# A change to a kernel

A Trainium2 kernel in raw Bass. Each change is traced through the code before it is run; then its result is given, and at the end why.

## The inputs

The reference program's inputs, by name, type and shape:

~~~text
x: float32 [2, 1024, 256]
ctx_1024: float32 [2, 64, 256]
mask_Bx1x1xS2_ff0: float32 [2, 1, 1, 64]
L0_attn_fwd_norm: float32 [256]
L0_attn_fwd_inproj: float32 [1024, 256]
L0_attn_fwd_convw: float32 [512, 4]
L0_attn_fwd_convb: float32 [512]
L0_attn_fwd_xproj: float32 [96, 512]
L0_attn_fwd_dtw: float32 [512, 64]
L0_attn_fwd_dtb: float32 [512]
L0_attn_fwd_Alog: float32 [512, 16]
L0_attn_fwd_Dp: float32 [512]
L0_attn_fwd_outproj: float32 [256, 512]
L0_attn_bwd_norm: float32 [256]
L0_attn_bwd_inproj: float32 [1024, 256]
L0_attn_bwd_convw: float32 [512, 4]
L0_attn_bwd_convb: float32 [512]
L0_attn_bwd_xproj: float32 [96, 512]
L0_attn_bwd_dtw: float32 [512, 64]
L0_attn_bwd_dtb: float32 [512]
L0_attn_bwd_Alog: float32 [512, 16]
L0_attn_bwd_Dp: float32 [512]
L0_attn_bwd_outproj: float32 [256, 512]
L0_attn_normf: float32 [256]
L0_xattn_Wq: float32 [256, 256]
L0_xattn_Wk: float32 [256, 256]
L0_xattn_Wv: float32 [256, 256]
L0_xattn_Wo: float32 [256, 256]
L0_ffn_ln1_g: float32 [256]
L0_ffn_ln1_b: float32 [256]
L0_ffn_ln2_g: float32 [256]
L0_ffn_ln2_b: float32 [256]
L0_ffn_w_qkv: float32 [256, 768]
L0_ffn_w_o: float32 [256, 256]
L0_ffn_w_gate: float32 [256, 8]
L0_ffn_w1: float32 [8, 256, 1024]
L0_ffn_b1: float32 [8, 1024]
L0_ffn_w2: float32 [8, 1024, 256]
L0_ffn_b2: float32 [8, 256]
L1_attn_norm_w: float32 [256]
L1_attn_in_proj_w: float32 [1024, 256]
L1_attn_conv_w: float32 [512, 1, 4]
L1_attn_conv_b: float32 [512]
L1_attn_x_proj_w: float32 [48, 512]
L1_attn_dt_proj_w: float32 [512, 16]
L1_attn_dt_proj_b: float32 [512]
L1_attn_A_log: float32 [512, 16]
L1_attn_D: float32 [512]
L1_attn_out_proj_w: float32 [256, 512]
L1_xattn_Wq: float32 [256, 256]
L1_xattn_bq: float32 [256]
L1_xattn_Wk: float32 [256, 256]
L1_xattn_bk: float32 [256]
L1_xattn_Wv: float32 [256, 256]
L1_xattn_bv: float32 [256]
L1_xattn_Wo: float32 [256, 256]
L1_xattn_bo: float32 [256]
L1_ffn_cn_w1: float32 [256, 256]
L1_ffn_cn_b1: float32 [256]
L1_ffn_cn_w2: float32 [256, 128]
L1_ffn_cn_b2: float32 [128]
L1_ffn_cn_w3: float32 [128, 64]
L1_ffn_cn_b3: float32 [64]
L1_ffn_cn_w4: float32 [64, 1]
L1_ffn_cn_b4: float32 [1]
L1_ffn_gc_w1: float32 [256, 128]
L1_ffn_gc_b1: float32 [128]
L1_ffn_gc_w2: float32 [128, 64]
L1_ffn_gc_b2: float32 [64]
L1_ffn_gc_w3: float32 [64, 1]
L1_ffn_gc_b3: float32 [1]
L1_ffn_adaptive_range: float32 [1]
~~~

## The kernel

This version passes the check below. Parts that the changes do not touch are left out, as marked.

~~~python
from contextlib import ExitStack
import concourse.bass as bass
from concourse import mybir
F32 = mybir.dt.float32
BF16 = mybir.dt.bfloat16
ACT = mybir.ActivationFunctionType
ALU = mybir.AluOpType
AX = mybir.AxisListType
P = 128
B, S, D = 2, 1024, 256
T = B * S
KD = D // P
CH = 512
NCH = T // CH
BCH = S // CH
EI = 512
EB = EI // P
NS = 16
# ... lines 19 to 21 left out
EPS = 1e-5
class Core:
    def __init__(self, nc, ctx, dram):
        self.nc, self.ctx, self.dram = nc, ctx, dram
# ... lines 26 to 29 left out
class Scope:
# ... lines 31 to 45 left out
        for sem in self.sems:
            core.nc.gpsimd.sem_clear(sem)
        core.cleared += self.sems
    def sb(self, name, shape, dt=F32):
        return self.stack.enter_context(self.core.nc.sbuf_tensor(self.tag + name, shape, dt))
    def psum(self, name, shape, dt=F32):
        return self.stack.enter_context(self.core.nc.psum_tensor(self.tag + name, shape, dt))
    def sem(self, name):
        self.sems.append(self.core.nc.alloc_semaphore(self.tag + name))
        return self.sems[-1]
# ... lines 56 to 62 left out
def start(core, consts):
    nc = core.nc
    with core.scope() as s:
        ident, ones = consts["ident"], consts["ones"]
# ... lines 67 to 87 left out
def norm(core, consts, src, dst, center, weight=None, bias=None, add_to=None, prefetch=()):
    with core.scope() as s:
        psum = s.psum("stat", [P, 2 * NCH, CH])
# ... lines 91 to 131 left out
        def _(dve):
# ... lines 133 to 139 left out
            for c in range(NCH):
# ... lines 141 to 156 left out
                if add_to is not None:
# ... lines 158 to 160 left out
        def _(act):
# ... lines 162 to 166 left out
            for c in range(NCH):
                act.wait_ge(var_ready, c + 1)
                act.activation(rstd[:, c, :], psum[:, c + NCH, :], ACT.Ln, bias=consts["eps"][:, 0:1])\
                   .then_inc(log_ready, 1)
            for c in range(NCH):
                act.wait_ge(log_ready, c + 1)
# ... lines 173 to 179 stand in the diff
    return units - lent(units)
def mixers(core, consts, xn, res, x, runs, post, source=None):
    dram = core.dram
    CHUNKS = [(r, b, c) for r in range(len(runs)) for b in range(B) for c in range(BCH)]
    NC = len(CHUNKS)
    PER_RUN = B * BCH
    steps = runs[0][2]
    with core.scope() as s:
        w_in = s.sb("w_in", [P, KD, 2 * EI])
        w_x = s.sb("w_x", [P, EB, XD])
        w_dt = s.sb("w_dt", [steps, EI])
        w_out = s.sb("w_out", [P, EB, D])
        taps = s.sb("taps", [P, EB * TAPS, P])
        cols = [s.sb(f"cols{r}", [P, 3, EB]) for r in range(len(runs))]
        a_neg = [s.sb(f"a_neg{r}", [P, EB * NS]) for r in range(len(runs))]
        in_x_loaded, in_z_loaded, x_loaded, dt_loaded, out_loaded, taps_loaded, small_loaded = (
            s.sem("in_x_loaded"), s.sem("in_z_loaded"), s.sem("x_loaded"), s.sem("dt_loaded"), s.sem("out_loaded"),
# ... lines 197 to 203 stand in the diff
        relu = pad[:, :, 0:CH]
        bc = s.sb("bc", [P, 2 * NS, CH])
        dbu = s.sb("dbu", [P, TERMS, CH])
        hc = s.sb("hc", [P, PRODUCTS, CH])
        y = [dx[:, p, 0:KD, :] for p in range(2)]
# ... lines 209 to 221 stand in the diff
        ln_log, rms_log, ln_rstd_ready, rms_rstd_ready = (s.sem("ln_log"), s.sem("rms_log"), s.sem("ln_rstd_ready"),
                                                          s.sem("rms_rstd_ready"))
        xn_ready, res_ready = s.sem("xn_ready"), s.sem("res_ready")
        work_ready = [s.sem("work_ready0"), s.sem("work_ready1")]
        work_free = [s.sem("work_free0"), s.sem("work_free1")]
        a_ready, x_scaled, z_scaled, front = s.sem("a_ready"), s.sem("x_scaled"), s.sem("z_scaled"), s.sem("front")
        u_ready, gate_ready, soft_step, soft_ready = (s.sem("u_ready"), s.sem("gate_ready"), s.sem("soft_step"),
                                                      s.sem("soft_ready"))
        dt_ready, dx_ready, stored = s.sem("dt_ready"), s.sem("dx_ready"), s.sem("stored")
# ... lines 231 to 267 stand in the diff
            r, b, c = CHUNKS[g]
            if not runs[r][3]:
                return t[:, k, (b * BCH + c) * CH:(b * BCH + c + 1) * CH]
            at = b * BCH + BCH - 1 - c
            return t[:, k, at * CH:(at + 1) * CH][:, ::-1]
        @block.sync
        def _(sp):
            def reload(w, tile_part, key, loaded):
                sp.wait_ge(work_ready[w % 2], w // 2 + 1)
                sp.dma_start(tile_part, key).then_inc(loaded, 16)
            def store_rows(g):
                w = tile["rows", g, 0]
                sp.wait_ge(work_free[w % 2], w // 2 + 1)
# ... lines 281 to 288 left out
            sp.dma_start(w_in[:, :, 0:EI], dram[f"{first}_in"][:, :, 0:EI]).then_inc(in_x_loaded, 16)
            sp.dma_start(taps[:], dram[f"{first}_taps"]).then_inc(taps_loaded, 16)
            for r, run in enumerate(runs):
                sp.dma_start(cols[r][:], dram[f"{run[0]}_cols"]).then_inc(small_loaded, 16)
                sp.dma_start(a_neg[r][:], dram[f"{run[0]}_alog"]).then_inc(small_loaded, 16)
            sp.dma_start(w_x[:], dram[f"{first}_x"]).then_inc(x_loaded, 16)
            sp.dma_start(w_dt[:], dram[f"{first}_dt"]).then_inc(dt_loaded, 16)
            sp.dma_start(w_in[:, :, EI:2 * EI], dram[f"{first}_in"][:, :, EI:2 * EI]).then_inc(in_z_loaded, 16)
            sp.dma_start(w_out[:], dram[f"{first}_out"]).then_inc(out_loaded, 16)
            store_rows(0)
            for n in range(0, NS, 2):
                spread(0, n)
            for g in range(NC):
                if g + 2 < NC and (g + 2) % PER_RUN == 0:
                    name = runs[CHUNKS[g + 2][0]][0]
# ... lines 304 to 316 stand in the diff
                if g + 1 < NC:
                    for n in range(0, NS, 2):
                        sp.wait_ge(product_ready, own((g + 1) * UNITS - NS + n + 2))
                        spread(g + 1, n)
        @block.tensor
        def _(pe):
            def mean(c):
                if source is not None:
# ... lines 325 to 347 left out
            def conv(g, m, j):
                w, source = tile["conv", g, m], tile["x", g, m]
# ... lines 350 to 356 left out
            def in_z(g, m, k):
                w = tile["gate", g, m]
                if k == 0:
                    pe.wait_ge(z_scaled, KD * (CHUNKS[g][0] + 1))
                    pe.wait_ge(work_free[w % 2], w // 2)
                mm = pe.matmul(bank(w), w_in[:, k, EI + m * P:EI + (m + 1) * P], tokens(xn, k, g),
                               start=(k == 0), stop=(k == KD - 1))
                if k == KD - 1:
                    mm.then_inc(work_ready[w % 2], 1)
            def rows(g, k):
                w = tile["rows", g, 0]
                if k == 0:
                    pe.wait_ge(x_loaded, 16 * (CHUNKS[g][0] + 1))
                    if g:
                        pe.wait_ge(u_ready, g)
                    else:
                        for source in (tile["conv", 0, EB - 2], tile["conv", 0, EB - 1]):
                            pe.wait_ge(work_free[source % 2], source // 2 + 1)
                    pe.wait_ge(work_free[w % 2], w // 2)
                mm = pe.matmul(bank(w)[0:XD], w_x[:, k, :], u[:, g % 2, k, :], start=(k == 0), stop=(k == EB - 1))
                if k == EB - 1:
                    mm.then_inc(work_ready[w % 2], 1)
            def steps_of(g, m):
                w, source = tile["dt", g, m], tile["rows", g, 0]
                if m == 0:
                    pe.wait_ge(dt_loaded, 16 * (CHUNKS[g][0] + 1))
                    pe.wait_ge(work_free[source % 2], source // 2 + 1)
                pe.wait_ge(work_free[w % 2], w // 2)
                pe.matmul(bank(w), w_dt[:, m * P:(m + 1) * P], xd[0:steps, :], start=True, stop=True)\
                  .then_inc(work_ready[w % 2], 1)
            def total(g, i):
# ... lines 388 to 402 stand in the diff
                    pe.wait_ge(out_loaded, 16 * (CHUNKS[g][0] + 1))
                    pe.wait_ge(y_ready, EB * (g + 1))
                    pe.wait_ge(work_free[w % 2], w // 2)
                mm = pe.matmul(bank(w), w_out[:, k, m * P:(m + 1) * P], dx[:, g % 2, k, :], start=(k == 0), stop=(k == EB - 1))
                if k == EB - 1:
                    mm.then_inc(work_ready[w % 2], 1)
            def var(g, k):
                w = tile["var", g, 0]
                if k == 0:
                    pe.wait_ge(squared, g + 1)
                    pe.wait_ge(work_free[w % 2], w // 2)
                mm = pe.matmul(bank(w), consts["ones"][:], square[g % 2][:, k, :], start=(k == 0), stop=(k == KD - 1))
                if k == KD - 1:
                    mm.then_inc(work_ready[w % 2], 1)
# ... lines 417 to 423 left out
            for m in range(EB):
                for j in range(TAPS):
                    conv(0, m, j)
            variance(1)
            mean(3)
            for k in range(EB):
                rows(0, k)
            for m in range(EB):
                steps_of(0, m)
# ... lines 433 to 438 stand in the diff
                for i in range(UNITS):
# ... lines 440 to 457 stand in the diff
            if post is not None:
                for k in range(KD):
                    var(NC - 1, k)
        @block.vector
        def _(dve):
            def scan(g, i):
                unit = g * UNITS + i
                begin = 0.0 if CHUNKS[g][2] == 0 else state[:, i:i + 1]
                if CHUNKS[g][2] and i == 0:
                    dve.wait_ge(kept, (g + 1) // 2 * (UNITS // 2))
                    dve.wait_ge(kept_lent, (g + 1) // 2 * sum(LENT))
# ... lines 469 to 477 stand in the diff
                dve.wait_ge(scanned, unit + 1)
                at = unit % SCANS
                if LENT[i - 1]:
                    dve.tensor_copy(state[:, i:i + 1], psum[:, at, CH - 1:CH]).then_inc(kept, 1)
                else:
                    dve.tensor_copy(state[:, i - 1:i + 1].unsqueeze(2), psum[:, at - 1:at + 1, CH - 1:CH]).then_inc(kept, 1)
            def weigh(unit):
                n = unit % NS
                dve.wait_ge(scanned, unit + 1)
                if unit % UNITS < NS:
                    dve.wait_ge(row_loaded[n // 2], 16 * (unit // UNITS + 1))
                if unit >= PRODUCTS:
# ... lines 490 to 501 stand in the diff
                                  ALU.subtract).then_inc(ln_centered, 1)
            def scale_xn(c):
                dve.wait_ge(rms_rstd_ready, c + 1)
                dve.tensor_tensor(xn[:, :, at(c)], res[:, :, at(c)],
                                  rms_rstd[c % 2].unsqueeze(1).to_broadcast([P, KD, CH]), ALU.mult).then_inc(xn_ready, 1)
            def add_res(g, m):
                if m == 0 and g < NCH:
                    dve.wait_ge(res_ready, KD * (g + 1))
                for other in (tile["out", g, 0], tile["out", g, 1]):
                    dve.wait_ge(work_ready[other % 2], other // 2 + 1)
                w = tile["out", g, m]
                dve.tensor_tensor(y[g % 2][:, m, :], bank(w), tokens(res, m, g), ALU.add).then_inc(work_free[w % 2], 1)
            def scale_y(g, m):
                dve.wait_ge(rstd_ready, g + 1)
                dve.scalar_tensor_tensor(out=y[g % 2][:, m, :], in0=y[g % 2][:, m, :], scalar=post[:, m:m + 1], in1=rstd[g % 2],
                                         op0=ALU.mult, op1=ALU.mult).then_inc(normed, 1)
            center(0)
            center(1)
            scale_xn(0)
# ... lines 521 to 531 stand in the diff
                    unit = g * UNITS + i
                    if g == 0 and i in (4, 8):
                        scale_xn(KD + i // 4 - 1)
                    scan(g, i)
                    if CHUNKS[g][2] + 1 < BCH and i % 2:
# ... lines 537 to 554 stand in the diff
                for m in range(KD):
                    scale_y(NC - 1, m)
        @block.scalar
        def _(act):
# ... lines 559 to 563 left out
            def rms_of(c):
# ... lines 565 to 567 left out
                act.activation(rms_rstd[c % 2], stat(c, 1), ACT.Ln, bias=consts["eps"][:, 1:2], scale=1.0 + EPS)\
                   .then_inc(rms_log, 1)
                act.wait_ge(rms_log, c + 1)
                act.activation(rms_rstd[c % 2], rms_rstd[c % 2], ACT.Exp, scale=-0.5).then_inc(rms_rstd_ready, 1)
            def ln_of(c):
                if c >= 2:
                    act.wait_ge(res_ready, KD * (c - 1))
                act.activation(ln_rstd[c % 2], stat(c, 1), ACT.Ln, bias=consts["eps"][:, 0:1]).then_inc(ln_log, 1)
                act.wait_ge(ln_log, c + 1)
                act.activation(ln_rstd[c % 2], ln_rstd[c % 2], ACT.Exp, scale=-0.5).then_inc(ln_rstd_ready, 1)
            def silu_conv(m):
                w = tile["conv", 0, m]
                act.wait_ge(work_ready[w % 2], w // 2 + 1)
                act.activation(u[:, 0, m, :], bank(w), ACT.Silu, bias=cols[0][:, 0, m:m + 1])\
                   .then_inc(work_free[w % 2], 1)
            def store_x(g, m):
                w = tile["x", g, m]
                if m == 0:
                    act.wait_ge(front, g + 1)
                act.wait_ge(work_ready[w % 2], w // 2 + 1)
                act.activation(pad[:, m, TAPS - 1:TAPS - 1 + CH], bank(w), ACT.Copy).then_inc(work_free[w % 2], 1)
# ... lines 589 to 595 stand in the diff
            def silu_u(g):
                for w in (tile["conv", g, EB - 2], tile["conv", g, EB - 1]):
                    act.wait_ge(work_free[w % 2], w // 2 + 1)
# ... lines 599 to 610 stand in the diff
                w = tile["rows", g, 0]
                if g:
                    act.wait_ge(stored, 16 * g)
                act.wait_ge(work_ready[w % 2], w // 2 + 1)
                act.activation(xd[:], bank(w)[0:XD], ACT.Copy).then_inc(work_free[w % 2], 1)
# ... lines 616 to 631 stand in the diff
                act.activation(square[g % 2], y[g % 2], ACT.Square).then_inc(squared, 1)
            def log_var(g):
                w = tile["var", g, 0]
                act.wait_ge(work_ready[w % 2], w // 2 + 1)
                act.activation(rstd[g % 2], bank(w), ACT.Ln, bias=consts["eps"][:, 0:1]).then_inc(work_free[w % 2], 1)
            def exp_var(g):
                w = tile["var", g, 0]
                act.wait_ge(work_free[w % 2], w // 2 + 1)
                act.activation(rstd[g % 2], rstd[g % 2], ACT.Exp, scale=-0.5).then_inc(rstd_ready, 1)
            def decay(g, i):
                unit = g * UNITS + i
                if i % NS == 0:
                    act.wait_ge(dt_ready, unit // NS + 1)
                if unit >= SCANS and LENT[(unit - SCANS) % UNITS]:
# ... lines 646 to 652 stand in the diff
            square_x(1)
            rms_of(0)
            ln_of(0)
            square_x(2)
            act.wait_ge(small_loaded, 32 * len(runs))
            for r in range(len(runs)):
                act.activation(a_neg[r][:], a_neg[r][:], ACT.Exp).then_inc(a_ready, 1)
            for r in range(len(runs)):
                act.wait_ge(a_ready, len(runs) + r)
                act.activation(a_neg[r][:], a_neg[r][:], ACT.Copy, scale=-1.0).then_inc(a_ready, 1)
# ... lines 663 to 671 left out
            for m in range(EB):
                store_steps(0, m)
# ... lines 674 to 677 left out
            act.wait_ge(a_ready, 2 * len(runs))
            for g in range(NC):
                for i in range(UNITS):
                    decay(g, i)
                    if g == 0 and i == 5:
                        rms_of(3)
# ... lines 684 to 711 stand in the diff
                square_y(NC - 1)
                log_var(NC - 1)
                exp_var(NC - 1)
        @block.gpsimd
        def _(pool):
            def scale_in(r, z, k):
                half = w_in[:, k, z * EI:(z + 1) * EI]
                pool.wait_ge((in_x_loaded, in_z_loaded)[z], 16 * (r + 1))
                pool.tensor_scalar(half, half, runs[r][1][:, k:k + 1], None, ALU.mult)\
                    .then_inc((x_scaled, z_scaled)[z], 1)
            def scale_res(c):
                pool.wait_ge(xn_ready, c + 1)
                pool.wait_ge(ln_rstd_ready, c + 1)
                for k in range(KD):
                    pool.tensor_tensor(res[:, k, at(c)], res[:, k, at(c)], ln_rstd[c % 2], ALU.mult).then_inc(res_ready, 1)
            def begin_pad(g):
                if g:
                    pool.wait_ge(dt_ready, EB * g)
                if CHUNKS[g][2] == 0:
                    pool.memset(pad[:, :, 0:TAPS - 1], 0.0).then_inc(front, 1)
# ... lines 732 to 739 stand in the diff
                elif g >= 2 and post is not None:
                    pool.wait_ge(normed, KD * (g - 1))
                elif g >= 2:
# ... lines 743 to 753 stand in the diff
                else:
                    w = tile["out", g, m]
                    pool.wait_ge(work_free[w % 2], w // 2 + 1)
                pool.tensor_tensor(tokens(x, m, g), tokens(x, m, g), y[g % 2][:, m, :], ALU.add).then_inc(x_added, 1)
            def term(g, i):
                unit = g * UNITS + i
                n = i % NS
                if n == 0:
                    pool.wait_ge(dx_ready, unit // NS + 1)
                if i < NS:
                    pool.wait_ge(row_loaded[n // 2], 16 * (g + 1))
                if unit >= TERMS:
                    pool.wait_ge(scanned, unit - TERMS + 1)
                pool.tensor_tensor(dbu[:, unit % TERMS, :], dx[:, g % 2, i // NS, :], bc[:, 2 * n, :], ALU.mult)\
                    .then_inc(dbu_ready, 1)
            def weigh_lent(unit):
                i = unit % UNITS
                pool.wait_ge(scanned, unit + 1)
# ... lines 772 to 784 stand in the diff
            for g in range(NC):
                for i in range(UNITS):
                    if g == 0 and i in (12, 18):
                        scale_res(KD + (i - 12) // 6)
# ... lines 789 to 812 stand in the diff
HD = D // H
SK = 64
QT = S // P
HB = P // HD
PAIRS = H // 2
def cross_attention(core, consts, name, x, causal):
    dram = core.dram
    with core.scope() as s:
        w = s.sb("w", [P, 4, KD, D])
        bias = s.sb("bias", [P, 3, KD])
# ... lines 823 to 842 left out
        SC, GB = 0, 4
# ... lines 844 to 896 left out
        def _(pe):
# ... lines 898 to 926 left out
            def var(c):
                if c < 2:
                    pe.wait_ge(squared, c + 1)
                    for k in range(KD):
                        mm = pe.matmul(stat_bank(c, 1), consts["ones"][:], square[:, c % 2, k, :],
                                       start=(k == 0), stop=(k == KD - 1))
                else:
                    pe.wait_ge(centered, c + 1)
                    pe.wait_ge(square_paired, c - 1)
                    mm = pe.matmul(stat_bank(c, 1), consts["ones"][:], pair[:, 1, :], start=True, stop=True)
                mm.then_inc(var_ready, 1)
# ... lines 938 to 950 left out
            def rows(c, i):
                b, n = c // BCH, c * TILES + i
                if i == 0:
                    pe.wait_ge(q_stored, KD * (c + 1))
                if n == 0:
                    pe.wait_ge(kd_ready, B * KD)
                    pe.wait_ge(k_stored, KD)
                    pe.wait_ge(vd_ready, B)
                if i < 2 and c:
                    pe.wait_ge(probs_ready, 4 * (c - 1) + 3 + i)
                if i >= 2:
                    pe.wait_ge(maxed, n - 1)
                late_here = causal and c % BCH == 0 and i == 0
                for hb in range(KD):
                    bank = banks[:, SC + 2 * (i % 2) + hb, :]
                    mm = pe.matmul(bank, q[:, hb, n * P:(n + 1) * P], kd[:, b, hb, :, :],
                                   start=True, stop=causal and not late_here)
                    if late_here:
                        pe.wait_ge(mask_ready, 1)
                        mm = pe.matmul(bank, consts["identb"][:], late[:, 0:SK].unsqueeze(1).to_broadcast([P, HB, SK]),
                                       start=False, stop=True)
                    if not causal:
                        if n == 0:
                            pe.wait_ge(mask_stored, 3 * 16)
                            pe.wait_ge(made, 3)
                        mm = pe.matmul(bank, ones3[:], maskb[:, b, :].unsqueeze(1).to_broadcast([3, HB, SK]),
                                       start=False, stop=True)
                mm.then_inc(scored, 1)
# ... lines 979 to 1034 left out
            def out(c):
                if c == 0:
                    pe.wait_ge(o_loaded, 16)
                pe.wait_ge(o_ready, KD * (c + 1))
                if c + 2 < NCH:
                    pe.wait_ge(q_stored, KD * (c + 3))
                for m in range(KD):
                    for k in range(KD):
                        mm = pe.matmul(banks[:, GB + m, :], w[:, 3, k, m * P:(m + 1) * P], o[:, c % 2, k, :],
                                       start=(k == 0), stop=(k == KD - 1))
                    mm.then_inc(out_ready, 1)
# ... lines 1046 to 1072 left out
        def _(dve):
# ... lines 1074 to 1078 left out
            def scale(c):
# ... lines 1080 to 1238 left out
        def _(pool):
# ... lines 1240 to 1256 left out
            def scale(c):
# ... lines 1258 to 1279 left out
WEIGHT_BANKS = (2, 3, 7)
E = 8
F = 1024
FB = F // P
def self_attention(core, consts, x, h, res, lns, zero):
    dram = core.dram
    with core.scope() as s:
# ... lines 1287 to 1331 left out
        UNITS = [(t, 0) for t in range(4)] + [(t, 1) for t in range(QT)]
# ... lines 1333 to 1395 left out
        def _(pe):
# ... lines 1397 to 1439 left out
            def max_tile(q, k):
# ... lines 1441 to 1451 left out
                bank = banks[:, i % 2, :]
# ... lines 1453 to 1466 left out
            def weight_tile(q, u, j):
# ... lines 1468 to 1480 left out
                bank = banks[:, WEIGHT_BANKS[i % len(WEIGHT_BANKS)], :]
# ... lines 1482 to 1543 left out
            for t in range(B * QT):
                bank = banks[:, t // 2 % 4, :]
# ... lines 1546 to 1670 left out
        def _(act):
# ... lines 1672 to 1676 left out
            def rstd_of(c):
# ... lines 1678 to 1680 left out
                act.activation(rstd[:, c % 2, 0, :], banks[:, VARS[c], :], ACT.Ln, bias=consts["eps"][:, 1:2],
                               scale=1.0 + EPS).then_inc(h_log, 1)
# ... lines 1683 to 1690 left out
            def split_qk(c, m):
# ... lines 1692 to 1695 left out
                act.activation(parts[:, c % 2, 0, m, :], banks[:, QK_BANKS[c][m], :], ACT.Copy,
                               scale=HD ** -0.5 if m < KD else 1.0).then_inc(split, 1)
# ... lines 1698 to 1788 left out
def experts(core, consts, h, res, x, xs_d, blank):
    dram = core.dram
    with core.scope() as s:
        NT = B * QT
        w_gate = s.sb("w_gate", [P, KD, E])
        b2 = s.sb("b2", [E, D])
        before = s.sb("before", [P, E, E])
# ... lines 1796 to 1802 left out
        shifted, prob, rank, kept, gate, picked, mask, count = (small[:, n] for n in range(8))
# ... lines 1804 to 1813 left out
        place = s.sb("place", [P, 2, NT], mybir.dt.int32)
# ... lines 1815 to 1834 left out
        loaded, step, exp_done, logits_ready = s.sem("loaded"), s.sem("step"), s.sem("exp_done"), s.sem("logits_ready")
        turned_ready, ht_ready = s.sem("turned_ready"), s.sem("ht_ready")
        mask_ready, counted, gate_ready, flat_ready, gate_stored = (
# ... lines 1838 to 1847 left out
        bias_ready, half_ready, y_ready, y_turned, added = (s.sem("bias_ready"), s.sem("half_ready"), s.sem("y_ready"),
# ... lines 1849 to 1883 left out
        def _(pe):
# ... lines 1885 to 1950 left out
            def bias(t2):
# ... lines 1952 to 2068 left out
        def _(act):
# ... lines 2070 to 2082 left out
            for b in range(NB):
                for f in range(FB):
# ... lines 2085 to 2088 left out
                    act.activation(hidden[:, b % 2, f, :], up[:, f, :], ACT.Gelu_apprx_tanh,
                                   bias=w1[:, b % 2, KD * F + f:KD * F + f + 1]).then_inc(hidden_ready, 1)
# ... lines 2091 to 2111 left out
def coupling(core, consts, r, x, out):
    dram = core.dram
    CYCLES = 3
    with core.scope() as s:
# ... lines 2116 to 2136 left out
        psum = s.psum("psum", [P, 8, CH])
        loaded, made, step = s.sem("loaded"), s.sem("made"), s.sem("step")
# ... lines 2139 to 2255 left out
        def _(dve):
            count = [1]
# ... lines 2258 to 2289 left out
def cols(a, n):
    return a.reshape(n, P).T
def rows(a):
    return a.reshape(-1, P, a.shape[-1]).transpose(1, 0, 2)
# ... lines 2294 to 2373 left out
def program(nc, dram, out, stages=range(6)):
    with ExitStack() as ctx:
        core = Core(nc, ctx, dram)
        def sb(name, shape, dt=F32):
            return ctx.enter_context(nc.sbuf_tensor(name, shape, dt))
        x = sb("x", [P, KD, T])
        consts = {"ident": sb("ident", [P, P]), "ones": sb("ones", [P, P]),
                  "eps": sb("eps", [P, 2]), "one": sb("one", [P, 1]), "norms": sb("norms", [P, 4, KD]), "identb": sb("identb", [P, P], BF16),
                  "head_mask": sb("head_mask", [P, HB]),
                  "pair_mask": sb("pair_mask", [P, 2])}
# ... lines 2384 to 2424 left out
    dram = {k: nc.dram_tensor(f"in_{k}", v.shape, mybir.dt.from_np(v.dtype), kind="ExternalInput").ap()
            for k, v in arrays.items()}
# ... lines 2427 to 2431 left out
~~~

## The check

Each version is built for the chip and then run in the instruction-level simulator with its race detector on. The run must end, and the outputs must be finite and agree with the reference within bounds. A version can fail by a data race, a semaphore race, a deadlock, NaN or inf, wrong values, a read of memory that it has not written, or a refusal by the build. The simulator fills memory that was never written with NaN and refuses most reads of bytes that still belong to an earlier tile.

## Change 1, to the kernel above

~~~diff
--- before.py
+++ after.py
@@ -173,7 +173,8 @@
                 act.activation(rstd[:, c, :], rstd[:, c, :], ACT.Exp, scale=-0.5).then_inc(rstd_ready, 1)
 UNITS = EB * NS
 SCANS, TERMS, PRODUCTS = 4, 3, 4
-LENT = [i < 3 * NS and i % 4 == 2 for i in range(UNITS)]
+LENT = [i < 3 * NS and i % NS in (2, 6, 8, 12, 14) for i in range(UNITS)]
+GATED, STEPS = 12, 6
 def lent(units):
     return units // UNITS * sum(LENT) + sum(LENT[:units % UNITS])
 def own(units):
@@ -197,7 +198,7 @@
             s.sem("taps_loaded"), s.sem("small_loaded"))
         first = runs[0][0]
         u = s.sb("u", [P, 2, EB, CH])
-        dt = s.sb("dt", [P, 2, EB, CH])
+        dt = s.sb("dt", [P, STEPS, CH])
         dx = s.sb("dx", [P, 2, EB, CH])
         gate = s.sb("gate", [P, EB, CH])
         pad = s.sb("pad", [P, EB, CH + TAPS - 1])
@@ -209,13 +210,14 @@
         square = [dx[:, p, KD:2 * KD, :] for p in range(2)]
         rstd = [dx[:, p, KD, :] for p in range(2)]
         xd = s.sb("xd", [XD, CH])
-        hs = s.sb("hs", [P, CH])
+        hs = s.sb("hs", [P, 2, CH])
+        skip_in = s.sb("skip_in", [P, EB, P])
         state = s.sb("state", [P, UNITS])
         psum = s.psum("psum", [P, 8, CH])
         rows_d = core.nc.dram_tensor(f"{first}_rows", (2, 2 * NS, CH), F32, kind="Internal").ap()
         squares = [dx[:, 1, KD * j:KD * j + KD, :] for j in range(2)]
-        ln_rstd = [gate[:, j, :] for j in range(2)]
-        rms_rstd = [gate[:, KD + j, :] for j in range(2)]
+        ln_rstd = [dt[:, EB + j, :] for j in range(2)]
+        rms_rstd = [u[:, 1, KD + j, :] for j in range(2)]
         source_loaded = [s.sem(f"source_loaded{c}") for c in range(NCH)]
         ln_mean, ln_centered, ln_squared, ln_var = (s.sem("ln_mean"), s.sem("ln_centered"), s.sem("ln_squared"),
                                                     s.sem("ln_var"))
@@ -231,37 +233,47 @@
         row_loaded = [s.sem(f"row_loaded{n}") for n in range(NS // 2)]
         decay_ready, dbu_ready, scanned, kept = (s.sem("decay_ready"), s.sem("dbu_ready"), s.sem("scanned"),
                                                  s.sem("kept"))
-        product_ready, product_used, y_read, y_ready = (s.sem("product_ready"), s.sem("product_used"),
-                                                        s.sem("y_read"), s.sem("y_ready"))
+        product_ready, product_used, skip_made, y_ready = (s.sem("product_ready"), s.sem("product_used"),
+                                                           s.sem("skip_made"), s.sem("y_ready"))
         product_lent, kept_lent = s.sem("product_lent"), s.sem("kept_lent")
         squared, rstd_ready, normed, x_added = (s.sem("squared"), s.sem("rstd_ready"), s.sem("normed"),
                                                 s.sem("x_added"))
         block = s.block()
         tile = {}
-        def place(kind, g, count):
-            for m in range(count):
+        def place(kind, g, which):
+            for m in which:
                 tile[kind, g, m] = len(tile)
-        for kind, count in (("x", EB), ("conv", EB), ("rows", 1), ("dt", EB)):
-            place(kind, 0, count)
-        place("x", 1, EB)
+        for kind, count in (("x", EB), ("conv", EB), ("rows", 1), ("dt", EB), ("gate", EB)):
+            place(kind, 0, range(count))
+        place("x", 1, range(EB))
         for g in range(NC + 1):
             if g + 1 < NC:
-                place("conv", g + 1, EB)
+                place("conv", g + 1, range(EB))
+            if 0 < g < NC:
+                place("gate", g, (EB - 1,))
             if g:
-                place("out", g - 1, KD)
+                place("out", g - 1, range(KD))
             if g + 1 < NC:
-                place("rows", g + 1, 1)
-                place("dt", g + 1, EB)
+                place("rows", g + 1, (0,))
+                place("gate", g + 1, (0,))
+                place("dt", g + 1, range(EB))
             if g and post is not None:
-                place("var", g - 1, 1)
-            if g < NC:
-                place("gate", g, EB)
+                place("var", g - 1, (0,))
+            if g + 1 < NC:
+                place("gate", g + 1, (1,))
             if g + 2 < NC:
-                place("x", g + 2, EB)
+                place("x", g + 2, range(EB))
+            if g + 1 < NC:
+                place("gate", g + 1, (2,))
         def bank(w):
             return psum[:, SCANS + 2 + w % 2, :]
         def at(c):
             return slice(c * CH, (c + 1) * CH)
+        def step(g, e):
+            return dt[:, (g * EB + e) % STEPS, :]
+        def steps2(g, half):
+            first_of = (g * EB + 2 * half) % STEPS
+            return dt[:, first_of:first_of + 2, :]
         def stat(c, var):
             return psum[:, SCANS + c % 2 if var else c, :]
         def tokens(t, k, g):
@@ -304,13 +316,14 @@
                     reload(tile["x", g + 1, EB - 1], w_in[:, :, 0:EI], dram[f"{name}_in"][:, :, 0:EI], in_x_loaded)
                     reload(tile["conv", g + 1, EB - 1], taps[:], dram[f"{name}_taps"], taps_loaded)
                     reload(tile["rows", g + 1, 0], w_x[:], dram[f"{name}_x"], x_loaded)
+                if g + 1 < NC and (g + 1) % PER_RUN == 0:
+                    name = runs[CHUNKS[g + 1][0]][0]
+                    reload(tile["gate", g, EB - 1], w_in[:, :, EI:2 * EI], dram[f"{name}_in"][:, :, EI:2 * EI], in_z_loaded)
                 if g + 1 < NC:
                     store_rows(g + 1)
                 if g + 2 < NC and (g + 2) % PER_RUN == 0:
+                    name = runs[CHUNKS[g + 2][0]][0]
                     reload(tile["dt", g + 1, EB - 1], w_dt[:], dram[f"{name}_dt"], dt_loaded)
-                if g + 1 < NC and (g + 1) % PER_RUN == 0:
-                    name = runs[CHUNKS[g + 1][0]][0]
-                    reload(tile["gate", g, EB - 1], w_in[:, :, EI:2 * EI], dram[f"{name}_in"][:, :, EI:2 * EI], in_z_loaded)
                 if g and g % PER_RUN == 0:
                     name = runs[CHUNKS[g][0]][0]
                     reload(tile["out", g - 1, KD - 1], w_out[:], dram[f"{name}_out"], out_loaded)
@@ -388,15 +401,20 @@
                 unit = g * UNITS + i
                 block_no, n = unit // NS, unit % NS
                 if n == 0 and block_no >= 2:
-                    pe.wait_ge(y_read, block_no - 1)
+                    pe.wait_ge(y_ready, block_no - 1)
                 elif n == 0:
                     pe.wait_ge(ln_log, block_no + 3)
+                if i == 0:
+                    pe.wait_ge(skip_made, (CHUNKS[g][0] + 1) * EB)
+                if n == 0:
+                    pe.matmul(psum[:, SCANS + block_no % 2, :], skip_in[:, i // NS, :],
+                              u[:, g % 2, i // NS, :], start=True, stop=False)
                 if LENT[i]:
                     pe.wait_ge(product_lent, lent(unit + 1))
                 else:
                     pe.wait_ge(product_ready, own(unit + 1))
                 pe.matmul(psum[:, SCANS + block_no % 2, :], consts["ident"][:], hc[:, unit % PRODUCTS, :],
-                          start=(n == 0), stop=(n == NS - 1)).then_inc(product_used, 1)
+                          start=False, stop=(n == NS - 1)).then_inc(product_used, 1)
             def out(g, m, k):
                 w = tile["out", g, m]
                 if k == 0:
@@ -433,6 +451,9 @@
             variance(2)
             for m in range(EB):
                 for k in range(KD):
+                    in_z(0, m, k)
+            for m in range(EB):
+                for k in range(KD):
                     in_x(1, m, k)
             variance(3)
             for g in range(NC):
@@ -440,18 +461,24 @@
                     total(g, i)
                     if g + 1 < NC and i < 16:
                         conv(g + 1, i // TAPS, i % TAPS)
-                    if g and 16 <= i < 24:
-                        out(g - 1, (i - 16) // EB, i % EB)
-                    if g + 1 < NC and 24 <= i < 28:
-                        rows(g + 1, i - 24)
-                    if g + 1 < NC and i in (30, 31, 34, 35):
-                        steps_of(g + 1, (30, 31, 34, 35).index(i))
-                    if g and post is not None and 36 <= i < 38:
-                        var(g - 1, i - 36)
-                    if i in (38, 39) or 42 <= i < 48:
-                        in_z(g, (38, 42, 44, 46).index(i - i % KD), i % KD)
+                    if g and i in (16, 17):
+                        in_z(g, EB - 1, i - 16)
+                    if g and 18 <= i < 26:
+                        out(g - 1, (i - 18) // EB, (i - 18) % EB)
+                    if g + 1 < NC and 26 <= i < 30:
+                        rows(g + 1, i - 26)
+                    if g + 1 < NC and i in (30, 31):
+                        in_z(g + 1, 0, i - 30)
+                    if g + 1 < NC and i in (32, 33, 36, 37):
+                        steps_of(g + 1, (32, 33, 36, 37).index(i))
+                    if g and post is not None and 38 <= i < 40:
+                        var(g - 1, i - 38)
+                    if g + 1 < NC and i in (46, 47):
+                        in_z(g + 1, 1, i - 46)
                     if g + 2 < NC and 50 <= i < 58:
                         in_x(g + 2, (i - 50) // KD, i % KD)
+                    if g + 1 < NC and i in (62, 63):
+                        in_z(g + 1, 2, i - 62)
             for m in range(KD):
                 for k in range(EB):
                     out(NC - 1, m, k)
@@ -469,9 +496,9 @@
                 dve.wait_ge(decay_ready, unit + 1)
                 dve.wait_ge(dbu_ready, unit + 1)
                 h = psum[:, unit % SCANS, :]
-                if LENT[i] and lent(unit):
-                    dve.wait_ge(product_lent, lent(unit))
-                dve.tensor_tensor_scan(hs[:] if LENT[i] else h, h, dbu[:, unit % TERMS, :], begin, ALU.mult, ALU.add)\
+                if LENT[i] and lent(unit) > 1:
+                    dve.wait_ge(product_lent, lent(unit) - 1)
+                dve.tensor_tensor_scan(hs[:, lent(unit) % 2, :] if LENT[i] else h, h, dbu[:, unit % TERMS, :], begin, ALU.mult, ALU.add)\
                    .then_inc(scanned, 1)
             def keep(g, i):
                 unit = g * UNITS + i
@@ -490,12 +517,16 @@
                     dve.wait_ge(product_used, unit - PRODUCTS + 1)
                 dve.tensor_tensor(hc[:, unit % PRODUCTS, :], psum[:, unit % SCANS, :], bc[:, 2 * n + 1, :], ALU.mult)\
                    .then_inc(product_ready, 1)
-            def skip(block_no):
+            def times_gate(block_no):
                 g, e = block_no // EB, block_no % EB
                 dve.wait_ge(product_used, NS * (block_no + 1))
-                dve.scalar_tensor_tensor(out=dx[:, g % 2, e, :], in0=u[:, g % 2, e, :],
-                                         scalar=cols[CHUNKS[g][0]][:, 2, e:e + 1], in1=psum[:, SCANS + block_no % 2, :],
-                                         op0=ALU.mult, op1=ALU.add).then_inc(y_read, 1)
+                dve.wait_ge(gate_ready, g + 1)
+                dve.tensor_tensor(dx[:, g % 2, e, :], psum[:, SCANS + block_no % 2, :], gate[:, e, :], ALU.mult)\
+                   .then_inc(y_ready, 1)
+            def keep_gate(m):
+                w = tile["gate", 0, m]
+                dve.wait_ge(work_ready[w % 2], w // 2 + 1)
+                dve.tensor_copy(gate[:, m, :], bank(w)).then_inc(work_free[w % 2], 1)
             def center(c):
                 dve.wait_ge(ln_mean, c + 1)
                 dve.tensor_tensor(res[:, :, at(c)], x[:, :, at(c)], stat(c, 0).unsqueeze(1).to_broadcast([P, KD, CH]),
@@ -521,11 +552,15 @@
             center(2)
             scale_xn(1)
             center(3)
-            dve.wait_ge(soft_ready, 1)
+            for m in range(2):
+                keep_gate(m)
             for e in range(EB):
-                dve.tensor_tensor(dt[:, 0, e, :], dt[:, 0, e, :], relu[:, e, :], ALU.add).then_inc(dt_ready, 1)
+                dve.wait_ge(soft_ready, e // 2 + 1)
+                dve.tensor_tensor(step(0, e), step(0, e), relu[:, e, :], ALU.add).then_inc(dt_ready, 1)
                 dve.wait_ge(dt_ready, e + 1)
-                dve.tensor_tensor(dx[:, 0, e, :], dt[:, 0, e, :], u[:, 0, e, :], ALU.mult).then_inc(dx_ready, 1)
+                dve.tensor_tensor(dx[:, 0, e, :], step(0, e), u[:, 0, e, :], ALU.mult).then_inc(dx_ready, 1)
+                if e < 2:
+                    keep_gate(2 + e)
             dve.wait_ge(small_loaded, 32 * len(runs))
             for g in range(NC):
                 for i in range(UNITS):
@@ -537,18 +572,14 @@
                         keep(g, i)
                     if unit and not LENT[(unit - 1) % UNITS]:
                         weigh(unit - 1)
-                    if i % NS == 3 and unit >= NS:
-                        skip(unit // NS - 1)
-                    if g and i == 26:
-                        add_res(g - 1, 0)
-                    if g and i == 27:
-                        add_res(g - 1, 1)
-                    if g and post is not None and i == 46:
-                        scale_y(g - 1, 0)
-                    if g and post is not None and i == 47:
-                        scale_y(g - 1, 1)
+                    if i % NS == GATED and unit >= NS:
+                        times_gate(unit // NS - 1)
+                    if g and i in (29, 30):
+                        add_res(g - 1, i - 29)
+                    if g and post is not None and i in (48, 49):
+                        scale_y(g - 1, i - 48)
             weigh(NC * UNITS - 1)
-            skip(NC * EB - 1)
+            times_gate(NC * EB - 1)
             for m in range(KD):
                 add_res(NC - 1, m)
             if post is not None:
@@ -589,7 +620,7 @@
             def store_conv(g, m):
                 w = tile["conv", g, m]
                 if m == 0 and g >= 2:
-                    act.wait_ge(y_read, EB * (g - 1))
+                    act.wait_ge(y_ready, EB * (g - 1))
                 act.wait_ge(work_ready[w % 2], w // 2 + 1)
                 act.activation(u[:, g % 2, m, :], bank(w), ACT.Identity, bias=cols[CHUNKS[g][0]][:, 0, m:m + 1])\
                    .then_inc(work_free[w % 2], 1)
@@ -599,12 +630,11 @@
                 act.activation(u[:, g % 2, :, :], u[:, g % 2, :, :], ACT.Silu).then_inc(u_ready, 1)
             def store_gate(g, m):
                 w = tile["gate", g, m]
-                if m == 0 and g:
-                    act.wait_ge(y_ready, EB * g)
+                act.wait_ge(y_ready, EB * (g - 1) + m + 1)
                 act.wait_ge(work_ready[w % 2], w // 2 + 1)
                 act.activation(gate[:, m, :], bank(w), ACT.Copy).then_inc(work_free[w % 2], 1)
             def silu_gate(g):
-                for w in (tile["gate", g, EB - 2], tile["gate", g, EB - 1]):
+                for w in (tile["gate", g, m] for m in range(EB)):
                     act.wait_ge(work_free[w % 2], w // 2 + 1)
                 act.activation(gate[:], gate[:], ACT.Silu).then_inc(gate_ready, 1)
             def store_rows(g):
@@ -616,16 +646,18 @@
             def store_steps(g, m):
                 w, bias = tile["dt", g, m], cols[CHUNKS[g][0]][:, 1, m:m + 1]
                 act.wait_ge(work_ready[w % 2], w // 2 + 1)
-                act.activation(dt[:, g % 2, m, :], bank(w), ACT.Abs, bias=bias)
+                act.activation(step(g, m), bank(w), ACT.Abs, bias=bias)
                 act.activation(relu[:, m, :], bank(w), ACT.Relu, bias=bias).then_inc(work_free[w % 2], 1)
             def soft_exp(g):
                 for w in (tile["dt", g, EB - 2], tile["dt", g, EB - 1]):
                     act.wait_ge(work_free[w % 2], w // 2 + 1)
-                act.activation(dt[:, g % 2, :, :], dt[:, g % 2, :, :], ACT.Exp, scale=-1.0).then_inc(soft_step, 1)
+                for half in range(2):
+                    act.activation(steps2(g, half), steps2(g, half), ACT.Exp, scale=-1.0).then_inc(soft_step, 1)
             def soft_log(g):
-                act.wait_ge(soft_step, g + 1)
-                act.activation(dt[:, g % 2, :, :], dt[:, g % 2, :, :], ACT.Ln, bias=consts["one"][:, 0:1])\
-                   .then_inc(soft_ready, 1)
+                for half in range(2):
+                    act.wait_ge(soft_step, 2 * g + half + 1)
+                    act.activation(steps2(g, half), steps2(g, half), ACT.Ln, bias=consts["one"][:, 0:1])\
+                       .then_inc(soft_ready, 1)
             def square_y(g):
                 for w in (tile["out", g, 0], tile["out", g, 1]):
                     act.wait_ge(work_free[w % 2], w // 2 + 1)
@@ -646,7 +678,7 @@
                     act.wait_ge(scanned, unit - SCANS + 1)
                 elif unit >= SCANS:
                     act.wait_ge(product_ready, own(unit - SCANS + 1))
-                act.activation(psum[:, unit % SCANS, :], dt[:, g % 2, i // NS, :], ACT.Exp,
+                act.activation(psum[:, unit % SCANS, :], step(g, i // NS), ACT.Exp,
                                scale=a_neg[CHUNKS[g][0]][:, i:i + 1]).then_inc(decay_ready, 1)
             act.preload_act_table_set("natural_log_exp_and_others")
             square_x(0)
@@ -684,28 +716,34 @@
                         ln_of(3)
                     if g == 0 and i < EB:
                         store_x(1, i)
+                    if g and i == 3:
+                        store_gate(g, 2)
                     if g + 1 < NC and i in (9, 13, 17, 21):
                         store_conv(g + 1, i // 4 - 2)
-                    if g + 1 < NC and i == 22:
+                    if g and i == 22:
+                        store_gate(g, EB - 1)
+                    if i == 23:
+                        silu_gate(g)
+                    if g + 1 < NC and i == 23:
                         silu_u(g + 1)
-                    if g and post is not None and i == 32:
+                    if g and post is not None and i == 34:
                         square_y(g - 1)
-                    if g + 1 < NC and i == 33:
+                    if g + 1 < NC and i == 35:
                         store_rows(g + 1)
-                    if g + 1 < NC and i in (36, 37, 40, 41):
-                        store_steps(g + 1, (36, 37, 40, 41).index(i))
-                    if g + 1 < NC and i == 42:
+                    if g + 1 < NC and i == 36:
+                        store_gate(g + 1, 0)
+                    if g + 1 < NC and i in (38, 39, 42, 43):
+                        store_steps(g + 1, (38, 39, 42, 43).index(i))
+                    if g + 1 < NC and i == 44:
                         soft_exp(g + 1)
-                    if g and post is not None and i == 44:
+                    if g and post is not None and i == 46:
                         log_var(g - 1)
-                    if g + 1 < NC and i == 44:
+                    if g + 1 < NC and i == 46:
                         soft_log(g + 1)
-                    if g and post is not None and i == 44:
+                    if g and post is not None and i == 46:
                         exp_var(g - 1)
-                    if i in (46, 49, 51, 53):
-                        store_gate(g, (46, 49, 51, 53).index(i))
-                    if i == 55:
-                        silu_gate(g)
+                    if g + 1 < NC and i == 51:
+                        store_gate(g + 1, 1)
                     if g + 2 < NC and i in (57, 59, 61, 63):
                         store_x(g + 2, (i - 57) // 2)
             if post is not None:
@@ -732,8 +770,8 @@
                 else:
                     pool.tensor_copy(pad[:, :, 0:TAPS - 1], pad[:, :, CH:CH + TAPS - 1]).then_inc(front, 1)
             def add_relu(g, e):
-                pool.wait_ge(soft_ready, g + 1)
-                pool.tensor_tensor(dt[:, g % 2, e, :], dt[:, g % 2, e, :], relu[:, e, :], ALU.add).then_inc(dt_ready, 1)
+                pool.wait_ge(soft_ready, 2 * g + e // 2 + 1)
+                pool.tensor_tensor(step(g, e), step(g, e), relu[:, e, :], ALU.add).then_inc(dt_ready, 1)
             def times_u(g, e):
                 if g >= 2 and e < KD:
                     pool.wait_ge(x_added, KD * (g - 1))
@@ -743,11 +781,12 @@
                     w = tile["out", g - 2, KD - 1]
                     pool.wait_ge(work_ready[w % 2], w // 2 + 1)
                 pool.wait_ge(dt_ready, EB * g + e + 1)
-                pool.tensor_tensor(dx[:, g % 2, e, :], dt[:, g % 2, e, :], u[:, g % 2, e, :], ALU.mult).then_inc(dx_ready, 1)
-            def times_gate(g, e):
-                pool.wait_ge(y_read, EB * g + e + 1)
-                pool.wait_ge(gate_ready, g + 1)
-                pool.tensor_tensor(dx[:, g % 2, e, :], dx[:, g % 2, e, :], gate[:, e, :], ALU.mult).then_inc(y_ready, 1)
+                pool.tensor_tensor(dx[:, g % 2, e, :], step(g, e), u[:, g % 2, e, :], ALU.mult).then_inc(dx_ready, 1)
+            def make_skip(r, e):
+                if r and e == 0:
+                    pool.wait_ge(product_used, r * PER_RUN * UNITS - NS + 1)
+                pool.tensor_scalar(skip_in[:, e, :], consts["ident"][:], cols[r][:, 2, e:e + 1], None, ALU.mult)\
+                    .then_inc(skip_made, 1)
             def add_x(g, m):
                 if post is not None:
                     pool.wait_ge(normed, KD * g + m + 1)
@@ -772,13 +811,16 @@
                 if unit >= PRODUCTS:
                     pool.wait_ge(product_used, unit - PRODUCTS + 1)
                 if CHUNKS[unit // UNITS][2] + 1 < BCH:
-                    pool.tensor_copy(state[:, i:i + 1], hs[:, CH - 1:CH]).then_inc(kept_lent, 1)
-                pool.tensor_tensor(hc[:, unit % PRODUCTS, :], hs[:], bc[:, 2 * (i % NS) + 1, :], ALU.mult)\
+                    pool.tensor_copy(state[:, i:i + 1], hs[:, lent(unit) % 2, CH - 1:CH]).then_inc(kept_lent, 1)
+                pool.tensor_tensor(hc[:, unit % PRODUCTS, :], hs[:, lent(unit) % 2, :], bc[:, 2 * (i % NS) + 1, :], ALU.mult)\
                     .then_inc(product_lent, 1)
             begin_pad(0)
             for z in range(2):
                 for k in range(KD):
                     scale_in(0, z, k)
+            pool.wait_ge(small_loaded, 32 * len(runs))
+            for e in range(EB):
+                make_skip(0, e)
             scale_res(0)
             scale_res(1)
             begin_pad(1)
@@ -789,24 +831,23 @@
                     if i >= TERMS and LENT[i - TERMS]:
                         weigh_lent(g * UNITS + i - TERMS)
                     term(g, i)
-                    if g and i in (3, 5, 7, 9):
-                        times_gate(g - 1, (i - 3) // 2)
                     if g + 2 < NC and (g + 2) % PER_RUN == 0 and i in (20, 22):
                         scale_in(CHUNKS[g + 2][0], 0, (i - 20) // 2)
-                    if g + 1 < NC and i in (47, 48, 50, 51):
-                        add_relu(g + 1, (47, 48, 50, 51).index(i))
-                    if g + 2 < NC and i == 52:
+                    if g + 1 < NC and (g + 1) % PER_RUN == 0 and i in (25, 27):
+                        scale_in(CHUNKS[g + 1][0], 1, (i - 25) // 2)
+                    if g + 1 < NC and 49 <= i < 53:
+                        add_relu(g + 1, i - 49)
+                    if g + 2 < NC and i == 53:
                         begin_pad(g + 2)
-                    if g + 1 < NC and i in (53, 54):
-                        times_u(g + 1, i - 51)
+                    if g + 1 < NC and i in (54, 55):
+                        times_u(g + 1, i - 52)
                     if g and i in (56, 57):
                         add_x(g - 1, i - 56)
                     if g + 1 < NC and i in (59, 61):
                         times_u(g + 1, (i - 59) // 2)
-                    if g and g % PER_RUN == 0 and i in (11, 13):
-                        scale_in(CHUNKS[g][0], 1, (i - 11) // 2)
-            for e in range(EB):
-                times_gate(NC - 1, e)
+                    if g + 1 < NC and (g + 1) % PER_RUN == 0 and i == 62:
+                        for e in range(EB):
+                            make_skip(CHUNKS[g + 1][0], e)
             for m in range(KD):
                 add_x(NC - 1, m)
 H = 16
~~~

### Trace

1. Hunks in order.
- LENT goes from 12 of 64 units to i%16 in (2,6,8,12,14) for i<48, 15 units; GATED=12 and STEPS=6 are new.
- dt becomes [P,6,CH].
- hs becomes two slots, skip_in is new, ln_rstd moves to dt slots 4 and 5, and rms_rstd moves to u[:,1,2:4].
- y_read goes and skip_made comes; the work tiles are renumbered, with gate tiles spread over chunks; step and steps2 are new.
- SP reloads the z half earlier.
- PE: a skip matmul opens each block, total waits on y_ready, and the in_z, out, rows, dt and var slots shift.
- DVE: the hs parity is used, times_gate replaces skip at i%16==12, and keep_gate is new.
- ACT: store_conv waits y_ready instead of y_read; store_gate, silu_gate and the soft steps move.
- Pool: times_gate is removed and make_skip is new; the z scaling, add_relu and times_u move.

2. Space. dt loses 2 slots of 2048 B (8 to 6). hs gains 2048 B and skip_in takes 4*128*4 = 2048 B. The net is 0 bytes, so space does not change.

3. Work ring: does PE issue in tile order? Startup numbers are x 0-3, conv 4-7, rows 8, dt 9-12, gate 13-16, x1 17-20. Then g=0 gives conv1 21-24, rows1 25, gate(1,0) 26, dt1 27-30, gate(1,1) 31, x2 32-35, gate(1,2) 36. g=1 gives conv2 37-40, gate(1,3) 41, out0 42-43, rows2 44, gate(2,0) 45, dt2 46-49, var0 50, and gate(2,1) 51. The PE slots (0-15, 16-17, 18-25, 26-29, 30-31, 32..37, 38-39, 46-47, 50-57, 62-63) follow that order. DVE drains 13-16 and ACT drains 17. PE starts w only after `pe.wait_ge(work_free[w % 2], w // 2)`, so increments of one parity from two engines stay ordered.

4. Startup. Does keep_gate(0) on DVE block what PE needs? Tile 13 needs tile 11 freed by store_steps(0,2) on ACT; center(3) and scale_xn(1) are already issued. Tile 17 needs tile 15, freed by keep_gate(2) after e=0, which needs soft_ready 1 only. Lines 674 to 677 on ACT are left out. The printed part shows no cycle.

5. dt slots. step(1,e) is 4,5,0,1 and step(2,e) is 2,3,4,5. first_of is always even, so pairs never wrap. Slot 4 holds ln_rstd[0], last read by scale_res(2) at pool i=12, and slot 5 by scale_res(3) at i=18. ACT writes slot 4 at i=38, behind decay(0,38), which waits scanned 35, which needs the pool's term(34). Slot 0 is rewritten at i=42, after decay(0,0..15). soft_ready counts 2g+half+1, and add_relu waits `2 * g + e // 2 + 1`. These agree.

6. rms_rstd in u[:,1,2:4]. The last reads are scale_xn(2) and scale_xn(3) at DVE i=4 and 8; store_conv(1,2) and (1,3) come at ACT i=17 and 21. decay(0,17) waits product_ready own(14), raised by DVE's weigh(13), after both reads. The values survive long enough.

7. hs and state. scan of lent number L waits product_lent L-1, so number L-2, the former user of the slot, has been weighed. Lent indices are all even, so keep at odd i takes state[i] from PSUM and pool takes a lent state[i-1]; kept_lent gains sum(LENT)=15 in each chunk with `CHUNKS[g][2] + 1 < BCH`. For i=8, L=2 and the wait is 1, met by weigh_lent(2) at pool i=5.

8. Skip matmul. `start=True, stop=False` opens the bank, and the sixteen ident matmuls follow with start=False. The PSUM page of the Trainium skill says that the first matmul of a group clears the bits and later ones add, so the sum is D*u plus the products. skip_made 4*(r+1) is met by make_skip after small_loaded. The operands are F32 in SBUF.

9. gate reuse. gate(g+1,0) is stored at ACT i=36 and waits y_ready 4g+1, raised at DVE i=28. m=1: ACT 51 against DVE 44. m=2: ACT i=3 of the next chunk against DVE i=60. m=3: ACT i=22 against DVE i=12 of the same chunk. Each wait looks at an earlier DVE position.

10. store_conv, the other consumer of y_ready on ACT. The wait was `act.wait_ge(y_read, EB * (g - 1))` and is now `act.wait_ge(y_ready, EB * (g - 1))`. It is called by `if g + 1 < NC and i in (9, 13, 17, 21): store_conv(g + 1, i // 4 - 2)`. At loop g=1, i=9, the call is store_conv(2,0), m=0, with function g=2, so ACT waits for y_ready >= 4. Who gives the fourth increment?

11. The only increments of y_ready are in DVE's times_gate, called by `if i % NS == GATED and unit >= NS: times_gate(unit // NS - 1)`. In chunk 0 it runs at i=28, 44 and 60 for blocks 0, 1 and 2, so y_ready is 3. Block 3 runs at unit 76, which is g=1, i=12.

12. Can DVE reach unit 76 while ACT stands at i=9? At each i, DVE first does scan, with `dve.wait_ge(decay_ready, unit + 1)`. Unit 74 (i=10) needs decay_ready 75. ACT issues decay(g,i) once per i before the stores: through i=9 of g=1 that is units 0..73, so decay_ready is 74. decay(1,10) stands behind the y_ready wait on ACT's in-order stream. DVE waits in scan(1,10), ACT waits for times_gate(3) two scans later. No other engine raises either semaphore. The removed skip ran at i%16==3, which gave y_read 4 at unit 67, ahead of ACT's i=9; moving the event to 12 puts it past the consumer.

13. Does this depend on NC? PER_RUN is 2*2=4, so NC is at least 4 and g=1 has g+1<NC. It holds on every schedule.

14. Remaining places. The z reload waits gate(g,3) at PE i=17, scale_in follows at pool 25 and 27, and in_z(g+1,0) is at PE 30: ordered. make_skip(r,0) waits product_used r*256-15, the first total of the last block, after the last skip matmul of the old run. No second fault is found.

15. Weighing: steps 10 to 13 give a certain cycle between ACT and DVE early in chunk 1. Nothing printed before that point races or reads unwritten bytes. The forecast is that the version stops in the first call to mixers, with ACT in store_conv(2,0) and DVE in scan(1,10), as a deadlock.

Verdict before the run: it deadlocks (chance of passing: 3 in 100).

### Result

The version deadlocked.

~~~text
DeadlockException: Deadlock detected!
simulate(): machine quiescent with 38 timeline(s) still parked — deadlock:
  Core 0: ACT waits for DVE, DVE waits for ACT.
  The program has branches, so an instruction said to be still to come may never run.
  Core 0: ACT is stuck at I-5859 (EventSemaphore, just before kernel.py:625): s3_y_ready (Sem154) is 3 and must be >= 4. DVE I-2707 (TensorTensor, kernel.py:524) would add 1, 
~~~

## Trying a fix

Steps 10 to 12 found this: s3_y_ready is 3 and ACT's wait in `store_conv(2, 0)` needs 4, which DVE would add. The slot of `u` is last read by the skip matmul, so `product_used` past the last block's first total suffices; `GATED` stays.

~~~diff
--- before.py
+++ after.py
@@ -621,5 +621,5 @@
                 w = tile["conv", g, m]
                 if m == 0 and g >= 2:
-                    act.wait_ge(y_ready, EB * (g - 1))
+                    act.wait_ge(product_used, (g - 1) * UNITS - NS + 1)
                 act.wait_ge(work_ready[w % 2], w // 2 + 1)
                 act.activation(u[:, g % 2, m, :], bank(w), ACT.Identity, bias=cols[CHUNKS[g][0]][:, 0, m:m + 1])\
~~~

For chunk 2 the wait is `product_used` 49, raised by total(0, 48) behind the last skip matmul, long before ACT's i=9 of chunk 1. Rows and the products with `dt` read that slot earlier. No space or count changes. The new risk is a missing order on `u`, but `make_skip` relies on the same count. A later fault in the rearranged ring or the change of run could still be hidden; the printed slots show none. Chance of passing: 86 in 100.

The patched version passed the check.

The run confirms that the wait on `product_used` removes the cycle and that the simulator finds no race on `u`; the patched version was not run on a chip. The patch cures the fault and keeps the whole change. At m = 0 it waits for the skip matmuls of all four blocks, and ACT never has to stop for that. For chunk 2, `decay(1, 9)` stands ahead of the wait in ACT's stream and needs DVE's `weigh(69)`, which itself waits for `product_used` 66, so the count of 49 has been passed by then.

## Why change 1 failed

A wait in an in-order stream must be met by increments that the producer can reach without anything standing behind that wait. The rule comes from the code's semaphore counts, with each engine's stream in order. A chip would hang too: the Trainium skill's hang page names unsatisfiable waits as a usual cause (not run). Before the change, `skip` at `i % NS == 3` raised `y_read` for block 3 at unit 67, ahead of the consumer.

The trace in hindsight. Steps 10 to 12 decided it, and they hold. Step 4 rested on left-out ACT lines, yet the run got past startup, which settles that doubt. Steps 5 to 9 and 14, on slot reuse, the skip matmul and the reloads, closed without a fault; the patched version passes the check with those lines unchanged. That pass settles them only for the simulator, and nothing for the chip.

To carry over. When the increment behind a wait moves to a later slot of an unrolled schedule, recount for every consumer the slot where its engine waits against the slot where the producer can give the needed count, including how far the producer can run while the consumer stands still.
